# A change to a kernel

A Trainium2 kernel in raw Bass. Each change is traced through the code before it is run; then its result is given, and at the end why.

## The inputs

The reference program's inputs, by name, type and shape:

~~~text
L0_attn_x: float32 [16, 256, 256]
L0_attn_wq_codes: float32 [256, 2048]
L0_attn_wq_scales: float32 [8, 2048]
L0_attn_bq: float32 [2048]
L0_attn_wk_codes: float32 [256, 2048]
L0_attn_wk_scales: float32 [8, 2048]
L0_attn_bk: float32 [2048]
L0_attn_wv_codes: float32 [256, 2048]
L0_attn_wv_scales: float32 [8, 2048]
L0_attn_bv: float32 [2048]
L0_attn_wo_codes: float32 [2048, 256]
L0_attn_wo_scales: float32 [64, 256]
L0_attn_bo: float32 [256]
L0_ffn_gate_weight: float32 [64, 256]
L0_ffn_Wg: float32 [64, 176, 256]
L0_ffn_Wu: float32 [64, 176, 256]
L0_ffn_Wd: float32 [64, 256, 176]
L0_ffn_Sg: float32 [352, 256]
L0_ffn_Su: float32 [352, 256]
L0_ffn_Sd: float32 [256, 352]
~~~

## The kernel

This version passes the check below. Parts that the changes do not touch are left out, as marked.

~~~python
from contextlib import ExitStack
import concourse.bass as bass
from concourse import mybir
F32 = mybir.dt.float32
F16 = mybir.dt.float16
U32 = mybir.dt.uint32
I32 = mybir.dt.int32
ALU = mybir.AluOpType
ACT = mybir.ActivationFunctionType
AX = mybir.AxisListType.X
NP = 8
NH = 16
NI = NP * NH
NU = 2 * NI
D = 256
E = 64
CAP = 96
NST = 8
SCALE = 128.0 ** -0.5
SX, SW, SQ, SV, SP_, SO = 4.0, 4.0, 16.0, 2.0, 64.0, 128.0
SG, SA = 64.0, 64.0
# ... lines 22 to 25 left out
FAR = 1.0e6
ROW = D + E + 1
# ... lines 28 to 42 stand in the diff
    order, part = ORDER[who][u % 2], 0
    for name, lag in order:
        w = u - lag
        if name in FIRST:
            assert w % 2 == 0
            if FIRST[name] <= w // 2 < NI:
                work[name](w // 2)
        elif name == "late":
            work[name](u)
        elif name == "bg":
            work[name](u, part, sum(n == "bg" for n, _ in order))
            part += 1
        elif 0 <= w < NU:
            work[name](w)
class Chain:
    def __init__(self, sem, plan):
        self.sem, self.plan, self.n = sem, plan, 0
    def step(self, engine, slot, fn, waits=()):
        before = self.n
        self.n += 1
        def run(eng):
            eng.wait_ge(self.sem, before)
            for s, v in waits:
                eng.wait_ge(s, v)
            fn(eng).then_inc(self.sem, 1)
        self.plan[engine].setdefault(slot, []).append(run)
        return self.n
def build(nc, x, wc, wsc, wo_c, wo_s, bqkv, bo, gateT, sguT, sdT, ewT, ewd, out):
    ctx = ExitStack()
    with ctx:
        def sb(name, shape, dt=F32):
            return ctx.enter_context(nc.sbuf_tensor(name, shape, dt))
# ... lines 75 to 81 stand in the diff
        Y = [nc.dram_tensor(f"Y{i}", [4096, D], F32, kind="Internal").ap() for i in range(2)]
        X = sb("X", [128, 4, 4, D])
        W = sb("W", [128, 4, 2, 4096], F16)
        SCf = sb("SCf", [128, 1408])
        SSf = sb("SSf", [128, 1024])
        XN = sb("XN", [128, 4, D])
        RB = sb("RB", [128, 8192])
        RBh = RB[:, :].bitcast(F16)
        XT = RBh[:, 0:4096].rearrange("p (b l c n) -> p b l c n", b=2, l=2, c=2)
# ... lines 91 to 97 stand in the diff
        HT = sb("HT", [128, 2, 2, 4096], F16)
        stage = HT[:, :, :, :].rearrange("p a b c -> p (a b c)").bitcast(F32).rearrange("p (k b n) -> p k b n",
                                                                                      k=2, b=NST)
        SC_, SS_ = stage[:, 0, :, :], stage[:, 1, :, :]
        W95 = sb("W95", [128, 32, E])
# ... lines 103 to 109 stand in the diff
        iota64 = sb("iota64", [128, E])
        iota8 = sb("iota8", [128, 8])
# ... lines 112 to 114 left out
        nm = sb("nm", [128, 4, 2])
        rs = sb("rs", [128, 4, 2])
        rr = sb("rr", [128, 4, 2])
# ... lines 118 to 120 left out
        Af = A[:, :, :].rearrange("p t n -> p (t n)")
# ... lines 122 to 125 left out
        NW = [nw[:, k, :, :] for k in range(2)] + [
            Af[:, 128 + k * 16:128 + (k + 1) * 16].rearrange("p (t n) -> p t n", t=4) for k in range(4)]
        gm0 = sb("gm0", [128, 4])
        gm1 = sb("gm1", [128, 4])
# ... lines 130 to 144 stand in the diff
        L = sb("L", [128, E])
        Ls = sb("Ls", [128, E])
        C1 = sb("C1", [128, 4, E])
        Lt = C1
        lowbits = C1[:, :, :].rearrange("p t e -> p (t e)").bitcast(U32)
        low1, low2 = Ms[:, 32:33], Ms[0:1, 33:34]
        low3 = Ms[0:1, 34:35].bitcast(U32)
        KP = Sx
        c8 = sb("c8", [128, 4, 8])
        ix = sb("ix", [128, 2, 4, 8], U32)
# ... lines 155 to 173 left out
        ac2 = take(2 * 192).rearrange("p (b j n) -> p b j n", b=2, j=2)
        OW = take(4 * 256).rearrange("p (b n) -> p b n", b=4)
# ... lines 176 to 181 left out
        x1 = [SCf[:, 0:1024].rearrange("p (t n) -> p t n", t=4), SSf[:, 0:1024].rearrange("p (t n) -> p t n", t=4),
              XN[:, :, :], P[:, :, :].rearrange("p a (b n) -> p (a b) n", n=D)] + [X[:, g, :, :] for g in range(4)]
        EG = RB[:, 0:NRING * 704].rearrange("p (b n) -> p b n", b=NRING)
        ED = RB[:, NRING * 704:NRING * (704 + 512)].rearrange("p (b n) -> p b n", b=NRING)
        W95T = HT[0:64, :, :, :].rearrange("p a b c -> p (a b c)").bitcast(F32)[:, 0:4096]
# ... lines 187 to 197 stand in the diff
        s_be = [sem(f"s_be{i}") for i in range(NB)]
        s_ya = [sem(f"s_ya{i}") for i in range(2)]
        s_o95 = [sem(f"s_o95{i}") for i in range(4)]
        s_ys = [sem(f"s_ys{i}") for i in range(2)]
        s_fl = [sem(f"s_fl{i}") for i in range(NP)]
        s_fc = [sem(f"s_fc{i}") for i in range(4)]
        plan = {k: {} for k in ("pe", "act", "act_late", "dve", "pool", "sp")}
# ... lines 205 to 211 stand in the diff
                for t in range(4):
                    r = eng.bn_stats(ST[which][:, t, :], src(t))
# ... lines 214 to 221 left out
            yield ch.step("dve", slots[1], lambda e: e.tensor_scalar(y.bitcast(I32), v.bitcast(I32), -0.5, RSQRT_MAGIC,
                                                              ALU.mult, ALU.add))
            for k in range(3):
                sl_ = slots[1 + k]
                yield ch.step("dve", sl_, lambda e: e.tensor_tensor(a, y, y, ALU.mult))
# ... lines 227 to 230 left out
        def normal(ch, which, slot, dst, src, waits=()):
# ... lines 232 to 234 left out
            def f(tiles):
                def run(eng):
                    for t in tiles:
                        r = eng.activation(dst(t), src(t), ACT.Identity, bias=NW[which][:, 3, t:t + 1],
                                           scale=NW[which][:, 1, t:t + 1])
# ... lines 240 to 251 left out
        def turn(ch, slot, src, c, dst, waits=(), wr=()):
# ... lines 253 to 262 left out
            p1_busy[slot] = (ch.sem, n)
# ... lines 264 to 266 left out
        def x_jobs(bp):
            g = bp % 4
            base = (bp - 1) * 32
# ... lines 270 to 288 left out
        def w_job(n):
# ... lines 290 to 292 left out
            def load(eng):
                if n >= NST:
                    eng.wait_ge(s["wl"], n - NST + 1)
# ... lines 296 to 311 left out
            def scaled(eng):
                eng.wait_ge(s_st[b], 16 * cnt)
                eng.tensor_tensor(SC_[:, b, :], SC_[:, b, :], SS_[:, b, :], ALU.mult).then_inc(s["wm"], 1)
            def high(eng):
                eng.wait_ge(s["wm"], n + 1)
                eng.activation(hi, SC_[:, b, :], ACT.Copy, scale=SW).then_inc(s["wh"], 1)
            def low(eng):
                eng.wait_ge(s["wh"], n + 1)
                eng.scalar_tensor_tensor(out=lo, in0=SC_[:, b, :], scalar=SW, in1=hi,
                                         op0=ALU.mult, op1=ALU.subtract).then_inc(s["wl"], 1)
                eng.wait_ge(s["wl"], n + 1)
                if n == 0:
                    eng.tensor_scalar(lowbits, lo.bitcast(U32), NOSIGN, None, ALU.bitwise_and).then_inc(s["lf"], 1)
# ... lines 325 to 331 left out
            plan["dve"].setdefault(slot if now else slot + 2, []).append(low)
            w_ready[wjobs[n]] = n + 1
        def flag_jobs():
            def rows(eng):
                eng.wait_ge(s["lf"], 32)
                return eng.tensor_reduce(low1, lowbits, AX, ALU.max)
            LC.step("dve", 25, rows)
            LC.step("pe", 27, lambda e: e.transpose(bP1[0:1, 0:128], low1, ident[:, :]), [k_read(27)])
            n = LC.step("dve", 28, lambda e: e.tensor_reduce(low2, bP1[0:1, 0:128], AX, ALU.max))
            p1_busy[27] = (LC.sem, n)
            return LC.step("dve", 28, lambda e: e.tensor_scalar(low3, low2, 1.0, None, ALU.min))
        ht_ready, acc_free, m_ready = {}, {}, {}
        def post_jobs(bp):
# ... lines 345 to 358 stand in the diff
                PO.step("pool" if bp + 1 < NP else "dve", at_(9 + h), lambda e, h=h: e.tensor_tensor(
                    X[:, g, 2 * h:2 * h + 2, :], X[:, g, 2 * h:2 * h + 2, :], A[:, 2 * h:2 * h + 2, :], ALU.add))
            put(stats, PO, 1, [at_(k) for k in (11, 12, 12, 13)], lambda t: X[:, g, t, :])
            w = []
            if bp >= 2:
                w = [(s_sc[rt], 16 * 24 * (bp // 2)), (s["hd"], 16 * (bp - 1))]
            n = put(normal, PO, 1, at_(13), lambda t: RT[:, rt, t, 0:D], lambda t: X[:, g, t, :], w)
            def store(eng, n=n):
                eng.wait_ge(s["po"], n)
# ... lines 368 to 372 left out
                eng.dma_start(Hd[bp * 512:(bp + 1) * 512, :].rearrange("(t p) d -> p t d", p=128),
                              RT[:, rt, :, 0:D]).then_inc(s["hd"], 16)
# ... lines 375 to 394 left out
            def gexp(eng):
                for t in range(4):
                    r = eng.activation(Sx[:, t, :], bP1[:, t * E:(t + 1) * E], ACT.Exp, bias=gm1[:, t:t + 1],
                                       scale=1.0 / (SX * SG), accum_out=gsum[:, t:t + 1])
                return r
            n = PO.step("act_late" if at_(22) < END else "act", at_(22), gexp)
            p1_busy[at_(21)] = (PO.sem, n)
            PO.step("dve", at_(23), lambda e: e.reciprocal(grec[:, :], gsum[:, :]))
            PO.step("dve", at_(23), lambda e: e.tensor_tensor(Sx[:, :, :], Sx[:, :, :],
                                                              grec[:, :].unsqueeze(2).broadcast_to([128, 4, E]), ALU.mult))
            PO.step("dve", at_(23), lambda e: e.tensor_reduce(
                gs[:, :, :], Sx[:, :, :].rearrange("p t (g k) -> p t g k", k=8), AX, ALU.max))
            def four(f):
                def run(eng):
                    for t in range(4):
                        r = f(eng, t)
                    return r
                return run
            PO.step("dve", at_(24), four(lambda e, t: e.max(g8[:, t, :], gs[:, t, :])))
            PO.step("dve", at_(24), four(lambda e, t: e.max_index(gi[:, t, :], g8[:, t, :], gs[:, t, :])))
            PO.step("dve", at_(24), lambda e: e.tensor_tensor(
                geq[:, :, :, :], iota8[:, :].unsqueeze(1).unsqueeze(1).broadcast_to([128, 4, 3, 8]),
                gi[:, :, 0:3].unsqueeze(3).broadcast_to([128, 4, 3, 8]), ALU.is_equal), [(s["cg"], 13)])
# ... lines 418 to 435 stand in the diff
                    o = bP1[:, t * E:(t + 1) * E]
                    eng.matmul(o, ones[:, :], MC[:, :], start=True, stop=False)
                    for q in range(t):
                        eng.matmul(o, ones[:, :], M[:, q, :], start=False, stop=False)
                    r = eng.matmul(o, tri[:, :], M[:, t, :], start=False, stop=True)
                return r
            PO.step("pe", at_(29), pos, [k_read(at_(29))])
            pp = bP1[:, 0:4 * E].rearrange("p (t e) -> p t e", t=4)
            PO.step("dve", at_(30), lambda e: e.scalar_tensor_tensor(
                out=W95[:, 4 * bp:4 * bp + 4, :], in0=pp, scalar=CAP - 1.5, in1=RT[:, rt, :, D:D + E],
                op0=ALU.is_ge, op1=ALU.mult))
            PO.step("dve", at_(30), lambda e: e.scalar_tensor_tensor(
                out=KP[:, :, :], in0=pp, scalar=CAP - 1.5, in1=M[:, :, :], op0=ALU.is_lt, op1=ALU.mult))
            n = PO.step("dve", at_(30), lambda e: e.scalar_tensor_tensor(
                out=C1[:, :, :], in0=pp, scalar=-float(E), in1=K64[:, :].unsqueeze(1).broadcast_to([128, 4, E]),
                op0=ALU.mult, op1=ALU.add))
            p1_busy[at_(29)] = (PO.sem, n)
# ... lines 453 to 458 left out
            for t in range(4):
                for k in range(6):
                    def scatter(eng, t=t, k=k, n=n):
                        eng.wait_ge(s["po"], n)
                        eng.wait_ge(s["bi"], 16 * 4)
                        eng.indirect_dma_start(BUF, bass.IndirectOffsetOnAxis(ap=ix[:, rt, t, k:k + 1], axis=0),
                                               RT[:, rt, t, :], None, bounds_check=CAP * E - 1, oob_is_err=False
                                               ).then_inc(s_sc[rt], 16)
                    plan["pool"].setdefault(at_(32 + t * 6 + k), []).append(scatter)
            PO.step("dve", at_(31), lambda e: e.tensor_reduce(
                Ms[:, :], M[:, :, :].rearrange("p t e -> p e t"), AX, ALU.add))
            PO.step("dve", at_(31), lambda e: e.tensor_tensor(MC[:, :], MC[:, :], Ms[:, :], ALU.add))
            PO.step("dve", at_(32), lambda e: e.scalar_tensor_tensor(
                out=Lt[:, :, :], in0=tid[:, 4 * bp:4 * bp + 4].unsqueeze(2).broadcast_to([128, 4, E]), scalar=1.0,
                in1=M[:, :, :], op0=ALU.add, op1=ALU.mult))
            PO.step("dve", at_(32), lambda e: e.tensor_reduce(
                Ls[:, :], Lt[:, :, :].rearrange("p t e -> p e t"), AX, ALU.max))
# ... lines 476 to 479 left out
        LOW_READY = flag_jobs()
        for bp in range(NP):
# ... lines 482 to 488 stand in the diff
        PO.step("dve", LAST, lambda e: e.tensor_reduce(lmax[:, :], bP1[0:E, 0:128], AX, ALU.max))
        PO_END = PO.step("dve", LAST, lambda e: e.tensor_scalar(lix[:, :], lmax[:, :], -1.0, 0.0, ALU.add, ALU.max))
        def last_tokens(eng):
            eng.wait_ge(s["po"], PO_END)
            eng.wait_ge(s["hd"], 16 * NP)
            eng.indirect_dma_start(LB[0:E, 0:D], None, Hd, bass.IndirectOffsetOnAxis(ap=lix[:, 0:1], axis=0),
                                   bounds_check=4095, oob_is_err=False).then_inc(s["lb"], 16)
        plan["pool"][LAST].append(last_tokens)
        def last_rows(eng):
            eng.wait_ge(s["lb"], 16)
            eng.wait_ge(s["po"], PO_END)
            eng.wait_ge(s["bi"], 16 * 4)
            eng.dma_start(BUF[(CAP - 1) * E:CAP * E, :], LB[0:E, :]).then_inc(s["dd"], 16)
        plan["sp"].setdefault(LAST + 2, []).append(last_rows)
# ... lines 503 to 509 stand in the diff
                    r = eng.matmul(banks[t // 2][:, t % 2 * 256:(t % 2 + 1) * 256],
                                   W95T[:, (4 * g + t) * 128:(4 * g + t + 1) * 128], OUT95[0:E, :],
# ... lines 512 to 521 left out
            for h in range(2):
                yield ch.step("dve", slot, lambda e, h=h: e.tensor_tensor(
                    half(f[:, 0], h), banks[h][:, :], half(f[:, 0], h), ALU.add))
# ... lines 525 to 528 left out
            w = [(s["po"], PO_END)] if g >= 4 else [(s["xr"], 64)]
# ... lines 530 to 539 left out
        def run_plan(who, eng, slot, k=0, n=1):
            fs = plan[who].get(slot, [])
            for f in fs[len(fs) * k // n:len(fs) * (k + 1) // n]:
                f(eng)
# ... lines 544 to 567 stand in the diff
                    eng.wait_ge(s["cg"], 11)
                    eng.dma_start(BUF[n * 1536:(n + 1) * 1536, :].rearrange("(k p) c -> p k c", p=128),
                                  zrow[:, :].unsqueeze(1).broadcast_to([128, 12, ROW])).then_inc(s["bi"], 16)
                if slot == 48:
                    eng.wait_ge(s["wl"], 32)
# ... lines 573 to 578 left out
                if 32 <= slot < 48 and slot % 2 == 0:
                    n = (slot - 32) // 2
                    eng.wait_ge(s["S"], slot)
                    eng.dma_start(Y[1][n * 512:(n + 1) * 512, :].rearrange("(k p) c -> p k c", p=128),
                                  zrow[:, 0:D].unsqueeze(1).broadcast_to([128, 4, D])).then_inc(s["yi"], 16)
            eng.wait_ge(s["wo"], NU)
# ... lines 585 to 590 left out
            def expert_rows(e):
# ... lines 592 to 594 left out
                    eng.wait_ge(s["wix"], e - NB + 1)
                eng.dma_start(BE[0:CAP, b, :], BUF.rearrange("(s e) c -> e s c", e=E)[e]).then_inc(s_be[b], 16)
# ... lines 597 to 603 stand in the diff
            for g in range(4):
                eng.dma_start(x1[g], Xd[g * 512:(g + 1) * 512, :].rearrange("(t p) d -> p t d", p=128)
                              ).then_inc(s["xr"], 16)
            for slot in TAIL:
                run_plan("sp", eng, slot)
# ... lines 609 to 619 left out
            for e in range(E):
# ... lines 621 to 625 left out
                eng.dma_start(OUT95[e:e + 1, :], OW[CAP - 1:CAP, e % 4, :]).then_inc(s_o95[e % 4], 16)
# ... lines 627 to 638 left out
        def _(eng):
            cg = [0]
            def c(ins, wait=False):
                ins.then_inc(s["cg"], 1)
                cg[0] += 1
                if wait:
                    eng.wait_ge(s["cg"], cg[0])
            c(eng.memset(ident[:, :], 0.0), True)
            c(eng.affine_select(out=ident[:, :], in_=ident[:, :], compare_op=ALU.not_equal, fill=1.0, base=0,
                                pattern=[[-1, 128]], channel_multiplier=1))
            run_plan("pool", eng, PRO)
            c(eng.memset(tri[:, :], 1.0), True)
            c(eng.affine_select(out=tri[:, :], in_=tri[:, :], compare_op=ALU.is_gt, fill=0.0, base=0,
                                pattern=[[1, 128]], channel_multiplier=-1))
            c(eng.memset(ones[:, :], 1.0))
            for t_, pat, base, cm in ((iota8, [[1, 8]], 0, 0), (iota64, [[1, E]], 0, 0), (K64, [[-1, E]], 8192, 0),
                                      (tid, [[128, 32]], 0, 1)):
                c(eng.iota(t_[:, :], pattern=pat, base=base, channel_multiplier=cm,
                           allow_small_or_imprecise_dtypes=True))
            c(eng.memset(zrow[:, :], 0.0), True)
            c(eng.memset(zrow[:, ROW - 1:ROW], FAR))
            c(eng.memset(MC[:, :], 0.0))
# ... lines 661 to 671 stand in the diff
                eng.wait_ge(s_ys[k], 16 * 4)
            eng.wait_ge(s["yi"], 16 * 8)
            for e in range(E):
# ... lines 675 to 678 left out
                eng.indirect_dma_start(Y[e % 2], bass.IndirectOffsetOnAxis(ap=wix[:, e % NB, :], axis=0),
                                       OW[0:CAP, e % 4, :], None, bounds_check=4095, oob_is_err=False,
                                       compute_op=ALU.add).then_inc(s_ya[e % 2], 16)
            run_plan("pool", eng, 1000)
        @block.tensor
        def _(eng):
            PASS = ((0, 0), (0, 1), (1, 0))
            def passes(w, low):
                return [p for p in PASS if low or p[w] == 0]
            def proj_qk(i, m, low):
                bp, h = i // NH, i % NH
                bk_ = bP0 if m == 0 else bP1
                eng.wait_ge(s["xc"], xt_ready[bp])
# ... lines 692 to 699 stand in the diff
                        eng.wait_ge(*p1_busy[2 * (i - 1) - 1])
                k, n = 0, 2 * len(passes(0, low))
                for c in range(2):
                    for a, b in passes(0, low):
                        r = eng.matmul(bk_[:, :], W[:, m, a, c * 2048 + h * 128:c * 2048 + (h + 1) * 128],
                                       XT[:, bp % 2, b, c, :], start=(k == 0), stop=(k == n - 1))
                        k += 1
                r.then_inc(s["q" if m == 0 else "k"], 1)
            def proj_v(j, low):
                g, t = j // 4, j % 4
                bp, hg = g // 4, g % 4
# ... lines 711 to 723 stand in the diff
                r.then_inc(s["v"], 1)
            def scores(u):
                i, q = u // 2, u % 2
                if q == 0:
                    eng.wait_ge(s["ql"], i + 1)
                    eng.wait_ge(s["kl"], i + 1)
                if u >= 2:
                    eng.wait_ge(s["e"], u - 1)
                for t in range(2):
                    for k, (a, b) in enumerate(PASS):
                        r = eng.matmul(bS[u % 2][:, t * 256:(t + 1) * 256],
# ... lines 735 to 761 stand in the diff
                i, q = u // 2, u % 2
                bp, h = i // NH, i % NH
                if bp == 0:
                    eng.wait_ge(s["wl"], w_ready[(3, h // 4, 1)])
                if h == 0 and bp:
                    eng.wait_ge(s["po"], acc_free[(bp - 1, q)])
                eng.wait_ge(s["ol"], u + 1)
                n = len(passes(1, low))
                for t in range(2):
                    for k, (a, b) in enumerate(passes(1, low)):
                        r = eng.matmul(bACC[q][:, t * 256:(t + 1) * 256], O[:, u % 2, a, t * 128:(t + 1) * 128],
                                       W[:, 3, b, h * 256:(h + 1) * 256], start=(h == 0 and t == 0 and k == 0),
                                       stop=(h == NH - 1 and k == n - 1), skip_group_check=True)
                r.then_inc(s["wo"], 1)
            run_plan("pe", eng, PRO)
            proj_qk(0, 0, True)
            proj_qk(0, 1, True)
            for j in range(3):
# ... lines 780 to 786 stand in the diff
            attention(range(0, 32), True)
            eng.wait_ge(s["lc"], LOW_READY)
            low = eng.value_load(low3[0:1, 0:1], min_val=0, max_val=1)
            with eng.If(low == 0):
                attention(range(32, END), False)
            with eng.Else():
                attention(range(32, END), True)
            def shared_up(k):
                g, j = divmod(k, 3)
                M_ = MT[j]
                if k == 0:
# ... lines 798 to 804 stand in the diff
                if j == 0:
                    eng.wait_ge(s["po"], ht_ready[g])
                for m in range(2):
                    q = 0
                    for c in range(2):
                        for a, b in PASS:
                            r = eng.matmul(GB[k % 2][m][0:M_, :], sgh[:, a, m, c, j * 128:j * 128 + M_],
# ... lines 812 to 814 left out
            def shared_down(g):
                eng.wait_ge(s["sal"], 3 * (g + 1))
                for t in range(4):
                    if t % 2 == 0:
                        if g == 0:
                            eng.wait_ge(s["po"], acc_free[(NP - 1, t // 2)])
# ... lines 821 to 836 left out
            for g in range(NP):
                if g == 0:
                    eng.wait_ge(s["sy"], 2 * NP)
                    eng.wait_ge(s["po"], PO_END)
# ... lines 841 to 854 left out
            def e_up(e):
# ... lines 856 to 862 left out
                for m in range(2):
                    for j in range(2):
                        for c in range(2):
                            o = (m * 2 + c) * 176 + j * 88
                            r = eng.matmul(bS[e % 2][0:88, (m * 2 + j) * CAP:(m * 2 + j + 1) * CAP],
                                           EG[:, b, o:o + 88], BT[:, e % 2, c * CAP:(c + 1) * CAP],
                                           start=(c == 0), stop=(c == 1))
                r.then_inc(s["eg"], 1)
            def e_down(e):
                b = e % NRING
                eng.wait_ge(s["eac"], e + 1)
# ... lines 874 to 880 stand in the diff
                if e < E:
# ... lines 882 to 886 left out
            run_plan("pe", eng, 1000)
        @block.scalar
        def _(eng):
            def q_high(i, m):
                h = i % NH
                eng.wait_ge(s["q" if m == 0 else "k"], i + 1)
                if i >= 2:
                    eng.wait_ge(s["S"], 2 * i - 2)
                if i == 0:
                    eng.wait_ge(s["c0"], 2)
                eng.activation(QK[:, i % 2, m, 0, :], (bP0 if m == 0 else bP1)[:, :], ACT.Identity,
                               bias=bqk[:, m, h:h + 1]).then_inc(s["qh" if m == 0 else "kh"], 1)
            def v_high(j):
# ... lines 900 to 906 stand in the diff
            q_high(0, 1)
            for j in range(3):
                v_high(j)
            def o_high(w):
                h = w // 2 % NH
                eng.wait_ge(s["pv"], w + 1)
                if w >= 2:
                    eng.wait_ge(s["wo"], w - 1)
                eng.activation(O[:, w % 2, 0, :], bO[:, 0:256], ACT.Identity, bias=bqk[:, 2, h:h + 1]
                               ).then_inc(s["oh"], 1)
# ... lines 917 to 935 stand in the diff
            eng.wait_ge(s["sw"], 16 * 4)
            eng.activation(sgh[:, 0, :, :, :], sgf, ACT.Copy, scale=SG).then_inc(s["swh"], 1)
            eng.activation(sdh[:, 0, 0:2, :], sdf[:, 0:2, :], ACT.Copy, scale=SG).then_inc(s["swh"], 1)
            eng.activation(sdh[0:96, 0, 2, :], sdf[0:96, 2, :], ACT.Copy, scale=SG).then_inc(s["swh"], 1)
            def act_up(k):
# ... lines 941 to 944 left out
                eng.activation(sl[0:MT[j], k % 2, :], GB[k % 2][0][0:MT[j], :], ACT.Silu, scale=1.0 / (SX * SG)
# ... lines 946 to 949 left out
                eng.activation(ah[0:MT[j], g % 2, 0, j, :], af[0:MT[j], k % 2, :], ACT.Copy).then_inc(s["sah"], 1)
            def act_down(g):
                for h in range(2):
# ... lines 953 to 955 left out
                    eng.activation(yst[:, g % 2, 2 * h:2 * h + 2, :].rearrange("p t n -> p (t n)"), bACC[h][:, :],
                                   ACT.Copy, scale=1.0 / (SA * SG)).then_inc(s["sy"], 1)
# ... lines 958 to 963 left out
            for g in range(NP):
# ... lines 965 to 967 left out
                eng.activation(W95T[:, g * 512:(g + 1) * 512], bACC[g % 2][0:E, :], ACT.Copy).then_inc(s["wtc"], 1)
            def e_silu(e):
# ... lines 970 to 972 left out
                eng.activation(sl2[0:88, e % 2, :], bS[e % 2][0:88, 0:192], ACT.Silu).then_inc(s["esl"], 1)
            def e_out(e):
                eng.wait_ge(s["eo"], e + 1)
# ... lines 976 to 982 stand in the diff
                    e_silu(e - 1)
                if 0 <= e - 2 < E:
                    e_out(e - 2)
# ... lines 986 to 992 stand in the diff
            def q_low(i, m):
                h = i % NH
                eng.wait_ge(s["qh" if m == 0 else "kh"], i + 1)
                eng.scalar_tensor_tensor(out=QK[:, i % 2, m, 1, :], in0=(bP0 if m == 0 else bP1)[:, :],
                                         scalar=bqk[:, m, h:h + 1], in1=QK[:, i % 2, m, 0, :],
# ... lines 998 to 1004 stand in the diff
            q_low(0, 1)
            for j in range(3):
                v_low(j)
            eng.wait_ge(s["gt"], 16)
            eng.tensor_scalar(gT[:, 0, :, :], gTf[:, :, :], SG, None, ALU.mult).then_inc(s["c0"], 1)
            eng.wait_ge(s["c0"], 3)
            eng.scalar_tensor_tensor(out=gT[:, 1, :, :], in0=gTf[:, :, :], scalar=SG, in1=gT[:, 0, :, :],
                                     op0=ALU.mult, op1=ALU.subtract).then_inc(s["c0"], 1)
# ... lines 1013 to 1023 stand in the diff
                                  ALU.max, negate=True).then_inc(s["mx"], 1)
            def neg_max(u):
                eng.wait_ge(s["mx"], u + 1)
                eng.tensor_scalar(nm[:, u % 4, :], nm0[:, u % 4, :], SCALE / (SQ * SQ), None, ALU.mult
                                  ).then_inc(s["nm"], 1)
            def o_low(w):
                h = w // 2 % NH
                eng.wait_ge(s["oh"], w + 1)
# ... lines 1032 to 1038 stand in the diff
                slot_work("dve", u, work)
            for n, (lo, f, hi) in enumerate(((sgh[:, 1, :, :, :], sgf, sgh[:, 0, :, :, :]),
# ... lines 1041 to 1043 left out
                for m in range(2 if n == 0 else 1):
                    pick = (lambda a: a[:, m, :, :]) if n == 0 else (lambda a: a)
                    r = eng.scalar_tensor_tensor(out=pick(lo), in0=pick(f), scalar=SG, in1=pick(hi),
                                                 op0=ALU.mult, op1=ALU.subtract)
                r.then_inc(s["swl"], 1)
            def dve_up(k):
                g, j = divmod(k, 3)
                eng.wait_ge(s["ssl"], k + 1)
                eng.scalar_tensor_tensor(out=af[0:MT[j], k % 2, :], in0=GB[k % 2][1][0:MT[j], :],
                                         scalar=SA / (SX * SG), in1=sl[0:MT[j], k % 2, :],
                                         op0=ALU.mult, op1=ALU.mult).then_inc(s["saf"], 1)
                eng.wait_ge(s["sah"], k + 1)
                eng.tensor_tensor(ah[0:MT[j], g % 2, 1, j, :], af[0:MT[j], k % 2, :],
                                  ah[0:MT[j], g % 2, 0, j, :], ALU.subtract).then_inc(s["sal"], 1)
# ... lines 1058 to 1061 left out
            def e_rows(e):
# ... lines 1063 to 1065 left out
                eng.tensor_copy(BT[:, e % 2, :], (bP0, bP1)[e % 2][:, 0:192]).then_inc(s["ebt"], 1)
                if e >= NB:
                    eng.wait_ge(s_ya[e % 2], 16 * ((e - NB) // 2 + 1))
                eng.tensor_copy(wix[:, e % NB, :], BE[0:CAP, e % NB, ROW - 1:ROW]).then_inc(s["wix"], 1)
            def e_act(e):
# ... lines 1071 to 1073 left out
                eng.tensor_tensor(ac2[0:88, e % 2, :, :].rearrange("p j n -> p (j n)"), bS[e % 2][0:88, 192:384],
                                  sl2[0:88, e % 2, :], ALU.mult).then_inc(s["eac"], 1)
# ... lines 1076 to 1112 left out
~~~

## The check

Each version is built for the chip and then run in the instruction-level simulator with its race detector on. The run must end, and the outputs must be finite and agree with the reference within bounds. A version can fail by a data race, a semaphore race, a deadlock, NaN or inf, wrong values, a read of memory that it has not written, or a refusal by the build. The simulator fills memory that was never written with NaN and refuses most reads of bytes that still belong to an earlier tile.

## Change 1, to the kernel above

~~~diff
--- before.py
+++ after.py
@@ -28,15 +28,17 @@
 NRING = 6
 NB = 6
 ORDER = {
-    "pe": ([("S", 0), ("Q", -2), ("PV", 2), ("WO", 3), ("PT", 1), ("bg", 0), ("K", -2)],
-           [("S", 0), ("V", -5), ("PT", 1), ("WO", 3), ("PV", 2), ("bg", 0)]),
-    "act": ([("bg", 0), ("Q", -2), ("late", 0), ("exp", 0), ("PT", 1)],
-            [("K", -1), ("O", 3), ("bg", 0), ("V", -5), ("PT", 1), ("exp", 0), ("late", 0), ("O", 2)]),
-    "dve": ([("recip", 1), ("O", 3), ("max", 0), ("bg", 0), ("nm", 0), ("bg", 0), ("bg", 0), ("bg", 0), ("bg", 0),
+    "pe": ([("S", 0), ("Q", -2), ("PV", 4), ("WO", 5), ("bg", 0), ("K", -2)],
+           [("S", 0), ("V", -3), ("WO", 5), ("PV", 4), ("bg", 0)]),
+    "act": ([("bg", 0), ("Q", -2), ("late", 0), ("exp", 0), ("P", 1), ("O", 5)],
+            [("K", -1), ("O", 5), ("bg", 0), ("V", -3), ("P", 1), ("exp", 0), ("late", 0)]),
+    "dve": ([("recip", 1), ("O", 5), ("max", 0), ("bg", 0), ("nm", 0), ("bg", 0), ("bg", 0), ("bg", 0), ("bg", 0),
              ("Q", -2), ("recip", 0)],
-            [("PT", 2), ("max", 0), ("O", 3), ("nm", 0), ("bg", 0), ("K", -1), ("bg", 0), ("V", -5), ("PT", 1)]),
-    "pool": ([("norm", 1), ("bg", 0)],
-             [("norm", 1), ("bg", 0)]),
+            [("max", 0), ("O", 5), ("nm", 0), ("bg", 0), ("K", -1), ("bg", 0), ("V", -3)]),
+    "pool": ([("norm", 1), ("bg", 0), ("P", 1)],
+             [("norm", 1), ("bg", 0), ("P", 1)]),
+    "sp": ([("bg", 0), ("T", 2)],
+           [("bg", 0), ("T", 2)]),
 }
 FIRST = {"Q": 1, "K": 1, "V": 3}
 def slot_work(who, u, work):
@@ -75,7 +77,7 @@
         def sem(name):
             return ctx.enter_context(nc.semaphore(name))
         bank = [ctx.enter_context(nc.psum_tensor(f"bank{i}", [128, 512], F32)) for i in range(8)]
-        bS, bPT, bO, bACC, bP0, bP1 = bank[0:2], bank[2], bank[3], bank[4:6], bank[6], bank[7]
+        bS, bV, bO, bACC, bP0, bP1 = bank[0:2], bank[2], bank[3], bank[4:6], bank[6], bank[7]
         Hd = nc.dram_tensor("Hd", [4096, D], F32, kind="Internal").ap()
         Xd = nc.dram_tensor("Xd", [2048, D], F32, kind="Internal").ap()
         BUF = nc.dram_tensor("BUF", [CAP * E, ROW], F32, kind="Internal").ap()
@@ -91,7 +93,8 @@
         QK = RBh[:, 4096:8192].rearrange("p (b m l n) -> p b m l n", b=2, m=2, l=2)
         V = RBh[:, 8192:16384].rearrange("p (b l t n) -> p b l t n", b=2, l=2, t=4)
         P = sb("P", [128, 2, 512])
-        PT = sb("PT", [128, 2, 2, 512], F16)
+        PH = sb("PH", [128, 2, 2, 512], F16)
+        PT = sb("PT", [128, 2, 2, 2, 2, 128], F16)
         O = sb("O", [128, 2, 2, 256], F16)
         A = sb("A", [128, 4, D])
         RT = sb("RT", [128, 2, 4, ROW])
@@ -103,7 +106,7 @@
         ident = sb("ident", [128, 128])
         tri = sb("tri", [128, 128], F16)
         ones = sb("ones", [128, 128], F16)
-        bo2 = sb("bo2", [128, 512])
+        bo1 = sb("bo1", [128, D])
         bqk = sb("bqk", [128, 3, NH])
         gTf = sb("gTf", [128, 2, E])
         gT = sb("gT", [128, 2, 2, E], F16)
@@ -130,15 +133,14 @@
         gsum = sb("gsum", [128, 4])
         grec = sb("grec", [128, 4])
         Sx = sb("Sx", [128, 4, E])
-        Tm = sb("Tm", [128, 4, E])
+        Tm = sb("Tm", [128, 4, E + 2])
         gs = sb("gs", [128, 4, 8])
         g8 = sb("g8", [128, 4, 8])
         gi = sb("gi", [128, 4, 8], U32)
         geq = sb("geq", [128, 4, 3, 8])
         gk = sb("gk", [128, 4, 8])
         t8 = sb("t8", [128, 4, 8])
-        ti = sb("ti", [128, 4, 8], U32)
-        teq = sb("teq", [128, 4, 6, E], F16)
+        Tr = sb("Tr", [128, 4, E + 2])
         M = sb("M", [128, 4, E], F16)
         MC = sb("MC", [128, E], F16)
         Ms = sb("Ms", [128, E])
@@ -187,11 +189,12 @@
         wix = sb("wix", [96, NB, 1], U32)
         lmax = sb("lmax", [64, 1])
         lix = sb("lix", [64, 1], U32)
-        names = ("c0 cg cd gt S nm e r pn pt ph pl pv oh ol wo q qh ql k kh kl v vh vl xc po wm wh wl "
+        names = ("c0 cg cd gt S nm e r pn ph pl pv oh ol wo q qh ql k kh kl v vh vl xc po wm wh wl "
                  "lf lc xr fo hd bi yi dd lb sw swh swl sg ssl saf sah sal sdn sy et ebt eg esl eac eo eow wix wt wtc").split()
         s = {n: sem(f"s_{n}") for n in names + ["mx"]}
         s_x = [sem(f"s_x{i}") for i in range(4)]
         s_st = [sem(f"s_st{i}") for i in range(NST)]
+        s_pt = [sem(f"s_pt{i}") for i in range(2)]
         s_x1 = [sem(f"s_x1{i}") for i in range(2)]
         s_sc = [sem(f"s_sc{i}") for i in range(2)]
         s_ew = [sem(f"s_ew{i}") for i in range(NRING)]
@@ -205,7 +208,7 @@
         XC, PO, LC = Chain(s["xc"], plan), Chain(s["po"], plan), Chain(s["lc"], plan)
         FC = [Chain(k, plan) for k in s_fc]
         PRO = -1
-        END = NU + 3
+        END = NU + 5
         def stats(ch, which, slots, src, waits=()):
             v, y, a, b = (NW[which][:, k, :] for k in range(4))
             def bn(eng):
@@ -345,14 +348,16 @@
             g, base = bp % 4, (bp + 1) * 32
             rt = bp % 2
             def at_(k):
-                return base + k
+                return base + k + 2
             for h in range(2):
                 acc_free[(bp, h)] = PO.step(
                     "dve", at_(2 + h),
-                    lambda e, h=h: e.scalar_tensor_tensor(out=A[:, 2 * h:2 * h + 2, :].rearrange("p t n -> p (t n)"),
-                                                          in0=bACC[h][:, :], scalar=1.0 / (SO * SW), in1=bo2[:, :],
+                    lambda e, h=h: e.scalar_tensor_tensor(out=A[:, 2 * h:2 * h + 2, :],
+                                                          in0=bACC[h][:, :].rearrange("p (t n) -> p t n", t=2),
+                                                          scalar=1.0 / (SO * SW),
+                                                          in1=bo1[:, :].unsqueeze(1).broadcast_to([128, 2, D]),
                                                           op0=ALU.mult, op1=ALU.add),
-                    [(s["wo"], (bp + 1) * 32 - 1 + h), (s["cd"], 16 * 3)])
+                    [(s["wo"], (bp + 1) * 32 - 1 + h), (s["cd"], 16 * 2)])
             put(stats, PO, 1, [at_(k) for k in (4, 5, 6, 7)], lambda t: A[:, t, :])
             put(normal, PO, 1, at_(7), lambda t: A[:, t, :], lambda t: A[:, t, :])
             for h in range(2):
@@ -418,18 +423,15 @@
             PO.step("dve", at_(24), lambda e: e.tensor_reduce(
                 gk[:, :, :], geq[:, :, :, :].rearrange("p t k g -> p t g k"), AX, ALU.max))
             PO.step("dve", at_(25), lambda e: e.tensor_tensor(
-                Tm[:, :, :].rearrange("p t (g k) -> p (t g) k", k=8),
-                Sx[:, :, :].rearrange("p t (g k) -> p (t g) k", k=8),
-                gk[:, :, :].rearrange("p t g -> p (t g)").unsqueeze(2).broadcast_to([128, 32, 8]), ALU.mult))
-            PO.step("dve", at_(25), four(lambda e, t: e.max(t8[:, t, :], Tm[:, t, :])))
-            PO.step("dve", at_(25), four(lambda e, t: e.max_index(ti[:, t, :], t8[:, t, :], Tm[:, t, :])))
-            for t in range(4):
-                PO.step("dve", at_(26 + t // 2), lambda e, t=t: e.tensor_tensor(
-                    teq[:, t, :, :], iota64[:, :].unsqueeze(1).broadcast_to([128, 6, E]),
-                    ti[:, t, 0:6].unsqueeze(2).broadcast_to([128, 6, E]), ALU.is_equal))
-            PO.step("dve", at_(27), four(lambda e, t: e.tensor_reduce(
-                M[:, t, :], teq[:, t, :, :].rearrange("p k e -> p e k"), AX, ALU.max)))
-            PO.step("dve", at_(28), lambda e: e.tensor_tensor(RT[:, rt, :, D:D + E], Tm[:, :, :], M[:, :, :], ALU.mult))
+                Tm[:, :, 0:E].rearrange("p t (g k) -> p t g k", k=8),
+                Sx[:, :, :].rearrange("p t (g k) -> p t g k", k=8),
+                gk[:, :, :].unsqueeze(3).broadcast_to([128, 4, 8, 8]), ALU.mult))
+            PO.step("dve", at_(25), lambda e: e.memset(Tm[:, :, E:E + 2], -1.0))
+            PO.step("dve", at_(25), four(lambda e, t: e.max(t8[:, t, :], Tm[:, t, 0:E])))
+            PO.step("dve", at_(26), lambda e: e.memset(t8[:, :, 6:8], -1.0))
+            PO.step("dve", at_(26), four(lambda e, t: e.match_replace(Tr[:, t, :], t8[:, t, :], Tm[:, t, :], -2.0)))
+            PO.step("dve", at_(27), lambda e: e.tensor_tensor(M[:, :, :], Tr[:, :, 0:E], Tm[:, :, 0:E], ALU.not_equal))
+            PO.step("dve", at_(28), lambda e: e.tensor_tensor(RT[:, rt, :, D:D + E], Tm[:, :, 0:E], M[:, :, :], ALU.mult))
             PO.step("dve", at_(28), lambda e: e.tensor_copy(RT[:, rt, :, D + E], tid[:, 4 * bp:4 * bp + 4]))
             def pos(eng):
                 for t in range(4):
@@ -482,7 +484,7 @@
             if bp + 1 < NP:
                 x_jobs(bp + 1)
             post_jobs(bp)
-        LAST = NU + 33
+        LAST = NU + 35
         PO.step("dve", LAST, lambda e: e.memset(LB[0:E, D:D + E], 1.0), [(s["wo"], NU)])
         PO.step("dve", LAST, lambda e: e.memset(LB[0:E, D + E:ROW], FAR))
         PO.step("pe", LAST, lambda e: e.transpose(bP1[0:E, 0:128], L[:, :], ident[:, :]))
@@ -503,7 +505,7 @@
         fin_out = {}
         def final_jobs(g):
             b, slot, ch = g % 4, 1000, FC[g % 4]
-            banks = ((bACC[0], bACC[1]), (bP0, bP1), (bS[0], bS[1]), (bPT, bO))[b]
+            banks = ((bACC[0], bACC[1]), (bP0, bP1), (bS[0], bS[1]), (bV, bO))[b]
             f = fin[g]
             def mm(eng):
                 for t in range(4):
@@ -544,24 +546,29 @@
         SLOTS = range(0, END)
         TAIL = range(END, last_slot + 1)
         def part_slot(k):
-            return NU + 4 + k * 28 // 16 if k < 17 else NU + 34 + k - 17
+            return NU + 6 + k * 28 // 16 if k < 17 else NU + 36 + k - 17
         PART = {part_slot(k): k for k in range(27)}
         def part(slot, after):
             g, rest = divmod(PART.get(slot, -1) - 2 - after, 3)
             return g if rest == 0 and 0 <= g < NP else None
-        GB = ((bS[0], bS[1]), (bPT, bO))
+        GB = ((bS[0], bS[1]), (bV, bO))
         MT = (128, 128, 96)
         block = ctx.enter_context(nc.Block())
         @block.sync
         def _(eng):
             eng.dma_start(bqk[:, :, :], bqkv).then_inc(s["cd"], 16)
-            for k in range(2):
-                eng.dma_start(bo2[:, 256 * k:256 * k + 256],
-                              bo.rearrange("(a n) -> a n", a=1).broadcast_to([128, 256])).then_inc(s["cd"], 16)
+            eng.dma_start(bo1[:, :], bo.rearrange("(a n) -> a n", a=1).broadcast_to([128, D])).then_inc(s["cd"], 16)
             eng.dma_start(gTf[:, :, :], gateT.rearrange("(c p) e -> p c e", p=128)).then_inc(s["gt"], 16)
             run_plan("sp", eng, PRO)
+            def turn_p(w):
+                eng.wait_ge(s["pl"], w + 1)
+                if w >= 2:
+                    eng.wait_ge(s["pv"], w - 1)
+                eng.dma_start_transpose(PT[:, w % 2, :, :, :, :].rearrange("p l t c q -> p (l t c) q"),
+                                        PH[:, w % 2, :, :].rearrange("p l n -> p (l n)")).then_inc(s_pt[w % 2], 16)
+            work = {"T": turn_p, "bg": lambda *a: run_plan("sp", eng, *a)}
             for slot in SLOTS:
-                run_plan("sp", eng, slot)
+                slot_work("sp", slot, work)
                 if 24 <= slot < 32 and slot % 2 == 0:
                     n = (slot - 24) // 2
                     eng.wait_ge(s["S"], slot)
@@ -597,7 +604,7 @@
             for e in range(NRING):
                 expert_weights(e)
             eng.wait_ge(s["swl"], 3)
-            eng.wait_ge(s["pt"], NU)
+            eng.wait_ge(s["pl"], NU)
             eng.wait_ge(s["xc"], XC.n)
             for k in range(2):
                 eng.wait_ge(s_x1[k], 16 * 2)
@@ -661,11 +668,16 @@
             c(eng.memset(L[:, :], 0.0))
             def norm(w):
                 eng.wait_ge(s["r"], w + 1)
-                p = P[:, w % 2, :].rearrange("p (t k) -> p t k", t=2)
-                eng.tensor_tensor(p, p, rr[:, w % 4, :].unsqueeze(2).broadcast_to([128, 2, 256]), ALU.mult
-                                  ).then_inc(s["pn"], 1)
+                for t in range(2):
+                    p = P[:, w % 2, t * 256:(t + 1) * 256]
+                    r = eng.tensor_scalar(p, p, rr[:, w % 4, t:t + 1], SP_, ALU.mult, ALU.mult)
+                r.then_inc(s["pn"], 1)
+            def p_low(w):
+                eng.wait_ge(s["ph"], w + 1)
+                eng.tensor_tensor(PH[:, w % 2, 1, :], P[:, w % 2, :], PH[:, w % 2, 0, :], ALU.subtract
+                                  ).then_inc(s["pl"], 1)
             for u in SLOTS:
-                slot_work("pool", u, {"norm": norm, "bg": lambda *a: run_plan("pool", eng, *a)})
+                slot_work("pool", u, {"norm": norm, "P": p_low, "bg": lambda *a: run_plan("pool", eng, *a)})
             for slot in TAIL:
                 run_plan("pool", eng, slot)
             for k in range(2):
@@ -692,8 +704,7 @@
                 if bp == 0:
                     eng.wait_ge(s["wl"], w_ready[(m, h // 4, 1)])
                 if m == 0:
-                    if i:
-                        eng.wait_ge(s["vl"], min(NI, i + 2))
+                    eng.wait_ge(s["ql"], i)
                 else:
                     eng.wait_ge(s["kl"], i)
                     if 2 * (i - 1) - 1 in p1_busy and i:
@@ -711,13 +722,11 @@
                 eng.wait_ge(s["xc"], xt_ready[bp])
                 if bp == 0:
                     eng.wait_ge(s["wl"], w_ready[(2, hg, 1)])
-                eng.wait_ge(s["ql"], 1 if j < 3 else min(NI, j - 1))
-                if j < 3:
-                    eng.wait_ge(s["vl"], j)
+                eng.wait_ge(s["vl"], j)
                 k, n = 0, 2 * len(passes(1, low))
                 for c in range(2):
                     for a, b in passes(1, low):
-                        r = eng.matmul(bP0[:, :], XT[:, bp % 2, a, c, t * 128:(t + 1) * 128],
+                        r = eng.matmul(bV[:, :], XT[:, bp % 2, a, c, t * 128:(t + 1) * 128],
                                        W[:, 2, b, c * 2048 + hg * 512:c * 2048 + (hg + 1) * 512],
                                        start=(k == 0), stop=(k == n - 1))
                         k += 1
@@ -735,27 +744,19 @@
                                        QK[:, i % 2, 0, a, q * 256 + t * 128:q * 256 + (t + 1) * 128],
                                        QK[:, i % 2, 1, b, q * 256:(q + 1) * 256], start=(k == 0), stop=(k == 2))
                 r.then_inc(s["S"], 1)
-            def turn_p(u):
-                eng.wait_ge(s["pn"], u + 1)
-                eng.wait_ge(s["pl"], u)
-                for kc in range(2):
-                    for t in range(2):
-                        r = eng.transpose(bPT[:, kc * 256 + t * 128:kc * 256 + (t + 1) * 128],
-                                          P[:, u % 2, t * 256 + kc * 128:t * 256 + (kc + 1) * 128], ident[:, :])
-                r.then_inc(s["pt"], 1)
             def pv(u):
                 i, q = u // 2, u % 2
                 h = i % NH
                 if u % 8 == 0:
                     eng.wait_ge(s["vl"], 4 * (i // 4 + 1))
-                eng.wait_ge(s["pl"], u + 1)
+                eng.wait_ge(s_pt[u % 2], 16 * (u // 2 + 1))
                 eng.wait_ge(s["ol"], u)
                 k = 0
                 for kc in range(2):
                     for a, b in PASS:
                         r = eng.matmul(bO[:, 0:256],
                                        V[:, i // 4 % 2, a, 2 * q + kc, h % 4 * 128:(h % 4 + 1) * 128],
-                                       PT[:, u % 2, b, kc * 256:(kc + 1) * 256], start=(k == 0), stop=(k == 5))
+                                       PT[:, u % 2, b, :, kc, :], start=(k == 0), stop=(k == 5))
                         k += 1
                 r.then_inc(s["pv"], 1)
             def proj_o(u, low):
@@ -780,7 +781,7 @@
                 proj_v(j, True)
             def attention(slots, low):
                 work = {"S": scores, "Q": lambda i: proj_qk(i, 0, low), "K": lambda i: proj_qk(i, 1, low),
-                        "V": lambda j: proj_v(j, low), "WO": lambda w: proj_o(w, low), "PT": turn_p, "PV": pv,
+                        "V": lambda j: proj_v(j, low), "WO": lambda w: proj_o(w, low), "PV": pv,
                         "bg": lambda *a: run_plan("pe", eng, *a)}
                 for u in slots:
                     slot_work("pe", u, work)
@@ -798,7 +799,7 @@
                     eng.wait_ge(s["swl"], 3)
                     eng.wait_ge(s["e"], NU)
                 if k == 1:
-                    eng.wait_ge(s["pl"], NU)
+                    eng.wait_ge(s["vl"], NI)
                     eng.wait_ge(s["ol"], NU)
                 if k >= 2:
                     eng.wait_ge(s["saf"], k - 1)
@@ -874,7 +875,7 @@
                 if e >= 2:
                     eng.wait_ge(s["eow"], e - 1)
                 for j in range(2):
-                    r = eng.matmul((bPT, bO)[e % 2][0:CAP, 0:256], ac2[0:88, e % 2, j, :],
+                    r = eng.matmul((bV, bO)[e % 2][0:CAP, 0:256], ac2[0:88, e % 2, j, :],
                                    ED[0:88, b, j * 256:(j + 1) * 256], start=(j == 0), stop=(j == 1))
                 r.then_inc(s["eo"], 1)
             for e in range(E + 2):
@@ -900,7 +901,7 @@
                 eng.wait_ge(s["v"], j + 1)
                 if j >= 8:
                     eng.wait_ge(s["pv"], 8 * (j // 4 - 1))
-                eng.activation(V[:, j // 4 % 2, 0, j % 4, :], bP0[:, :], ACT.Copy, scale=SV / (SX * SW)
+                eng.activation(V[:, j // 4 % 2, 0, j % 4, :], bV[:, :], ACT.Copy, scale=SV / (SX * SW)
                                ).then_inc(s["vh"], 1)
             run_plan("act", eng, PRO)
             q_high(0, 0)
@@ -917,19 +918,19 @@
             def exp(u):
                 eng.wait_ge(s["nm"], u + 1)
                 if u >= 2:
-                    eng.wait_ge(s["pt"], u - 1)
+                    eng.wait_ge(s["pl"], u - 1)
                 for t in range(2):
                     r = eng.activation(P[:, u % 2, t * 256:(t + 1) * 256], bS[u % 2][:, t * 256:(t + 1) * 256],
                                        ACT.Exp, bias=nm[:, u % 4, t:t + 1], scale=SCALE / (SQ * SQ),
                                        accum_out=rs[:, u % 4, t:t + 1])
                 r.then_inc(s["e"], 1)
             def p_high(w):
-                eng.wait_ge(s["pt"], w + 1)
+                eng.wait_ge(s["pn"], w + 1)
                 if w >= 2:
-                    eng.wait_ge(s["pv"], w - 1)
-                eng.activation(PT[:, w % 2, 0, :], bPT[:, :], ACT.Copy, scale=SP_).then_inc(s["ph"], 1)
+                    eng.wait_ge(s_pt[w % 2], 16 * (w // 2))
+                eng.activation(PH[:, w % 2, 0, :], P[:, w % 2, :], ACT.Copy).then_inc(s["ph"], 1)
             work = {"O": o_high, "Q": lambda i: q_high(i, 0), "K": lambda i: q_high(i, 1), "V": v_high,
-                    "exp": exp, "PT": p_high, "bg": lambda *a: run_plan("act", eng, *a),
+                    "exp": exp, "P": p_high, "bg": lambda *a: run_plan("act", eng, *a),
                     "late": lambda u: run_plan("act_late", eng, u)}
             for u in SLOTS:
                 slot_work("act", u, work)
@@ -976,7 +977,7 @@
                 if e >= 4:
                     eng.wait_ge(s_ya[e % 2], 16 * (e // 2 - 1))
                     eng.wait_ge(s_o95[e % 4], 16 * (e // 4))
-                eng.activation(OW[0:CAP, e % 4, :], (bPT, bO)[e % 2][0:CAP, 0:256], ACT.Copy,
+                eng.activation(OW[0:CAP, e % 4, :], (bV, bO)[e % 2][0:CAP, 0:256], ACT.Copy,
                                scale=BE[0:CAP, e % NB, D + e:D + e + 1]).then_inc(s["eow"], 1)
             for e in range(E + 2):
                 if 0 <= e - 1 < E:
@@ -986,7 +987,7 @@
             run_plan("act", eng, 1000)
         @block.vector
         def _(eng):
-            eng.wait_ge(s["cd"], 16 * 3)
+            eng.wait_ge(s["cd"], 16 * 2)
             eng.tensor_scalar(bqk[:, 0:2, :], bqk[:, 0:2, :], SQ, None, ALU.mult).then_inc(s["c0"], 1)
             eng.tensor_scalar(bqk[:, 2, :], bqk[:, 2, :], SO, None, ALU.mult).then_inc(s["c0"], 1)
             run_plan("dve", eng, PRO)
@@ -998,7 +999,7 @@
                                          op0=ALU.add, op1=ALU.subtract).then_inc(s["ql" if m == 0 else "kl"], 1)
             def v_low(j):
                 eng.wait_ge(s["vh"], j + 1)
-                eng.scalar_tensor_tensor(out=V[:, j // 4 % 2, 1, j % 4, :], in0=bP0[:, :], scalar=SV / (SX * SW),
+                eng.scalar_tensor_tensor(out=V[:, j // 4 % 2, 1, j % 4, :], in0=bV[:, :], scalar=SV / (SX * SW),
                                          in1=V[:, j // 4 % 2, 0, j % 4, :], op0=ALU.mult, op1=ALU.subtract
                                          ).then_inc(s["vl"], 1)
             q_low(0, 0)
@@ -1013,11 +1014,6 @@
             def recip(w):
                 eng.wait_ge(s["e"], w + 1)
                 eng.reciprocal(rr[:, w % 4, :], rs[:, w % 4, :]).then_inc(s["r"], 1)
-            def p_low(w):
-                eng.wait_ge(s["ph"], w + 1)
-                eng.scalar_tensor_tensor(out=PT[:, w % 2, 1, :], in0=bPT[:, :], scalar=SP_,
-                                         in1=PT[:, w % 2, 0, :], op0=ALU.mult, op1=ALU.subtract
-                                         ).then_inc(s["pl"], 1)
             def row_max(u):
                 eng.wait_ge(s["S"], u + 1)
                 eng.tensor_reduce(nm0[:, u % 4, :], bS[u % 2][:, :].rearrange("p (t k) -> p t k", t=2), AX,
@@ -1032,7 +1028,7 @@
                 eng.scalar_tensor_tensor(out=O[:, w % 2, 1, :], in0=bO[:, 0:256], scalar=bqk[:, 2, h:h + 1],
                                          in1=O[:, w % 2, 0, :], op0=ALU.add, op1=ALU.subtract
                                          ).then_inc(s["ol"], 1)
-            work = {"recip": recip, "PT": p_low, "max": row_max, "nm": neg_max, "O": o_low,
+            work = {"recip": recip, "max": row_max, "nm": neg_max, "O": o_low,
                     "Q": lambda i: q_low(i, 0), "K": lambda i: q_low(i, 1), "V": v_low,
                     "bg": lambda *a: run_plan("dve", eng, *a)}
             for u in SLOTS:
~~~

### Trace

1. The diff, hunk by hunk.
 - ORDER: PV lag 2→4, WO 3→5, V −5→−3, O 3→5. PE "PT" is gone. ACT and Pool gain "P", and SP gains a list with "T" at lag 2.
 - Bank 2 is renamed bPT→bV. New PH [128,2,2,512] fp16, PT reshaped to 6-D, bo2→bo1, Tm widened to 66, Tr added, ti and teq dropped.
 - Semaphore pt removed, s_pt[2] added. END is NU+5, at_ gains 2, LAST is NU+35, part_slot gains 2.
 - Attention output add uses bo1 broadcast, and cd waits drop from 48 to 32. Top-6 mask now uses match_replace.
 - SP gets turn_p as a DMA transpose. The wait on pt NU becomes pl NU.
 - Pool norm scales by SP_, and p_low moves from DVE to Pool.
 - proj_qk waits ql, proj_v waits vl and writes bV, pv waits s_pt, shared_up waits vl NI.
 - exp waits pl, and p_high reads P and writes PH.

2. Layout of the transpose. PH per partition q holds (l, n) with n = t·256 + c·128 + k, so 1024 columns form 8 blocks (l t c). The destination `"p l t c q -> p (l t c) q"` has 8 blocks of 128. pv reads `PT[:, u % 2, b, :, kc, :]`, which is [128, 2, 128] = 256 columns in order t·128+q, the old order. The dtype is 2-byte, the destination is SBUF and the issuer is SP, which the Trainium skill's DMA page allows for transposes. All of them are on one stream. This closes.

3. Is PH or PT overwritten early? p_high(2) waits s_pt[0] ≥ 16, so transpose 0 has landed. turn_p(2) waits pv ≥ 1, so pv(0) is finished with PT[0]. Transposes 0 and 2 share s_pt[0], but turn_p(2) follows pv(0), which waited for 16. P itself: exp(u) waits `pl` ≥ u−1, and p_low(u−2) follows p_high(u−2) through ph. At w=255 the pattern is the same: pv(255) waits 16·128. Closed.

4. Scale. P is now 64·p after norm, PH high is its fp16 copy, and low is the difference. 64·SV = 128 = SO, so values match the old ones. The norm scalar operands are one [P,1] pointer and one immediate. Closed.

5. Banks. In attention, bP0 now carries only Q: proj_qk(i,0) waits ql ≥ i. There bV carries only V: proj_v(j) waits vl ≥ j. V for u=0 needs vl ≥ 4. v_low(3) is in slot 3 (w = 3+3 = 6, j = 3), and pv(0) is in slot 4. v_high(8) in slot 13 needs pv ≥ 8, meaning pv(7) in slot 11. Closed.

6. cd: the SP block issues bqk and bo1, 32 in total, matching both waits of 16·2. The mask: t8[6:8] = −1 and Tm's two tail columns are −1, so match_replace consumes those for the two spare values and turns the six top entries into −2. `not_equal` gives M. Every operand is written before it is read in the PO chain.

7. Slots of the tail. WO(255) runs in slot 260, inside END = 261. acc for bp=7, h=0 is in slot 260 and h=1 in 261, as 258 and 259 stood against 259 before. at_(32) for bp=7 is 290, with LAST = 291. The pool scatter keys 290 to 313 include 291. Closed. Whether a turn of x_jobs shares a shifted P1 slot depends on lines left out.

8. Progress within a slot, ACT against DVE. Question: is every O step of DVE preceded by its ACT partner without a circle? slot_work takes `ORDER[who][u % 2]`, so even slots use the first list.
 - ACT even: `("bg", 0), ("Q", -2), ("late", 0), ("exp", 0), ("P", 1), ("O", 5)`.
 - DVE even: `("recip", 1), ("O", 5), ("max", 0), ("bg", 0), ("nm", 0), ...`.

9. First trips. Slots 0 to 4: w = u−5 is negative, so no O step. Slot 5 (odd): ACT runs K, then o_high(0), which waits pv ≥ 1. pv(0) is issued by PE in slot 4 and needs s_pt[0] ≥ 16 from SP slot 2. DVE runs max(5), then o_low(0), then nm(5). ACT's O precedes exp(5), so oh reaches 1 and DVE goes on. No circle here.

10. Slot 6 (even). DVE: recip(5), then o_low(1), whose wait is `eng.wait_ge(s["oh"], w + 1)`, so oh ≥ 2. Only o_high increments oh. o_high(1) belongs to ACT at w=1, thus u=6, placed after exp(6). exp(6) begins with `eng.wait_ge(s["nm"], u + 1)`, so nm ≥ 7. The seventh increment of nm comes from neg_max(6), which DVE runs in slot 6 after o_low(1). Therefore DVE waits for ACT, and ACT waits for DVE.

11. Could another path break it? The slot lists hold no other "O" for w=1: ACT's odd list gives w=0 in slot 5 and w=2 in slot 7. The old odd list ended with `("O", 2)`, which ran the odd w one slot before DVE's even `("O", 3)`. The corresponding early step is absent now. Engine queues cannot skip a blocked instruction: the Trainium skill's TensorE page states that ScalarE and VectorE queues are strict FIFO. So oh stays at 1 and nm at 6.

12. PE then stalls too: scores(8) waits e ≥ 7, and proj_o(1) in slot 6 waits ol ≥ 2. Pool and SP starve after it. The stall does not depend on timing or on an unseen line.

13. Weighing. The buffers, transposes and masks traced above close. SBUF grows by 4096 − 1024 − 3072 − 128 + 1056 + 32 = 960 bytes per partition, a small amount. The circle in slot 6 is met on every schedule and before most of the changed tail. The forecast is a hang of ACT and DVE at the second output head-half.

Verdict before the run: it deadlocks (chance of passing: 3 in 100).

### Result

The version deadlocked.

~~~text
DeadlockException: Deadlock detected!
simulate(): machine quiescent with 35 timeline(s) still parked — deadlock:
  core 0 I-113: parked on SemWait { wait: SyncWait { sync_type: semaphore, id: 111, ant_name: Some("s_pv"), wait_mode: sem_ge_imm, wait_value: Some(3), wait_reg: None }, receive_overhead_ns: 0 }
  core 0 I-1626: parked on SemWait { wait: SyncWait { sync_type: semaphore, id: 109, ant_name: Some("s_ph"), wait_mode: sem_ge_imm, wait_value: Some(6), wait_reg: None }, receive_overhead_ns: 35 }
  core 0 I-23401: parked on SemWait { wait: SyncWait { sync_type: semaphore, id: 124, ant_name: Some("s_xc"), wait_mode: sem_ge_imm, wait_value: Some(35), wait_reg: None }, receive_overhead_ns: 8 }
[cut]
~~~

## Trying a fix

Step 10 found the DVE side: o_low(1) waits for oh 2, which comes from the O after exp; but ACT parks before exp(6), in late(6) on xc 35, which DVE's bg of slot 6 would raise behind o_low(1). Two of the printed waits are downstream: s_pv 3 is likely turn_p(4), s_ph 6 is p_low(5); s_xc 35 is ACT's own wait, the late step of slot 6. The list is cut. ACT's even O must precede exp and bg.

~~~diff
--- before.py
+++ after.py
@@ -31,5 +31,5 @@
     "pe": ([("S", 0), ("Q", -2), ("PV", 4), ("WO", 5), ("bg", 0), ("K", -2)],
            [("S", 0), ("V", -3), ("WO", 5), ("PV", 4), ("bg", 0)]),
-    "act": ([("bg", 0), ("Q", -2), ("late", 0), ("exp", 0), ("P", 1), ("O", 5)],
+    "act": ([("O", 5), ("bg", 0), ("Q", -2), ("late", 0), ("exp", 0), ("P", 1)],
             [("K", -1), ("O", 5), ("bg", 0), ("V", -3), ("P", 1), ("exp", 0), ("late", 0)]),
     "dve": ([("recip", 1), ("O", 5), ("max", 0), ("bg", 0), ("nm", 0), ("bg", 0), ("bg", 0), ("bg", 0), ("bg", 0),
~~~

In even slot u, o_high(u-5) now runs first and needs only pv(u-5), which PE issues in slot u-1, so DVE passes o_low and reaches neg_max. Placing O before late also frees an ACT late step that waits for DVE in the same slot. No count or space changes, and w=255 still falls in slot 260. The remaining risk is in left-out SP waits that now precede turn_p, and in P1 slots shifted by two. Chance of passing: 77 in 100.

The patched version passed the check.

The pass confirms that the circle is gone on the simulator; the patched version was not run on a chip. The patch cures the fault and keeps every lag. ACT's even bg and Q steps now wait behind O.

"must precede exp and bg" is too strong on bg, which is a guess at left-out lines, and it leaves out late: the printed s_xc 35 is late(6), so late as well as exp has to be cleared. "needs only pv(u-5)" is also false: from w = 2, `o_high` waits `wo` ≥ w−1.

## Why change 1 failed

The rule comes from the code's wait order and from the strict FIFO that the Trainium skill's TensorE page gives for ScalarE and VectorE: a parked wait holds back every later step of its engine, so a producer may not stand behind a wait that its consumer's engine satisfies only after the consumer's own wait for that producer.

Before the change, ACT's odd list ended with `("O", 2)`, which ran `o_high(1)` in slot 3, before DVE's `o_low(1)` in slot 4. A chip would meet the same waits in the same order and would hang too; this was not run.

The trace in hindsight. The forecast of a deadlock was right, and steps 10 and 11 decided it.

Step 12 names the wrong place for PE: "scores(8) waits e ≥ 7, and proj_o(1) in slot 6 waits ol ≥ 2". Those waits exist, but PE reaches neither. Its even list has `("PV", 4)` before `("WO", 5)`, so it parks in `pv(2)` on `eng.wait_ge(s["ol"], u)` with u = 2.

The other numbers recount correctly, the 960 bytes among them. The pass of the patched version settles, for the simulator and its inputs, the transpose layout, the mask, the banks and the shifted tail. The doubt in step 7 about `x_jobs` rested on left-out lines, and that pass answers it for the check.

To carry over. When lags or positions in per-engine slot lists change, write out each parity's lists side by side. Check that a producer step does not sit behind a wait whose increment comes after its consumer on the other engine.
